# Evacuating the Gram products from PSUM: one whole-bank copy per step, alternating between ScalarE and VectorE, with pads cleared in PSUM and the warm-up moved to a ring bank

A Trainium2 kernel in raw Bass, reviewed for correctness before it was run.

## The reference

~~~python
import numpy as np
import jax
import jax.numpy as jnp
def _softmax(x, axis=-1):
    return jax.nn.softmax(x, axis=axis)
def _gelu(x):
    return jax.nn.gelu(x, approximate=True)
def _silu(x):
    return jax.nn.silu(x)
def _sigmoid(x):
    return jax.nn.sigmoid(x)
def _layernorm(x, axis=-1, eps=1e-05):
    m = jnp.mean(x, axis=axis, keepdims=True)
    v = jnp.var(x, axis=axis, keepdims=True)
    return (x - m) / jnp.sqrt(v + eps)
def _scatter_add(tgt, idx, src, axis=0):
    return tgt.at[idx].add(src)
def _segment_sum(src, seg, n):
    return jax.ops.segment_sum(src, seg, n)
kernel_name = 'mk_dlrm_tower_d1_rec_r8_ae7144'
def setup_inputs(seed: int=0):
    np.random.seed(seed)
    _w = jnp.asarray
    def _rec_inputs():
        import jax
        import jax.numpy as jnp
        _tk = jax.random.key(seed)
        ids = jnp.stack([jax.random.randint(jax.random.fold_in(_tk, 200 + f), (2048,), 0, v, jnp.int32) for f, v in enumerate([1250, 1250, 1000, 125000, 12500, 1000, 1250, 1250, 12500, 1250, 1000, 1250, 1000, 1000, 1000, 1000, 1250, 1250, 12500, 1000, 1250, 12500, 1250, 1000, 12500, 1000])], axis=1)
        tbl_0 = 0.05 * jax.random.normal(jax.random.fold_in(_tk, 500 + 0), (1250, 128), jnp.float32)
        tbl_1 = 0.05 * jax.random.normal(jax.random.fold_in(_tk, 500 + 1), (1250, 128), jnp.float32)
        tbl_2 = 0.05 * jax.random.normal(jax.random.fold_in(_tk, 500 + 2), (1000, 128), jnp.float32)
        tbl_3 = 0.05 * jax.random.normal(jax.random.fold_in(_tk, 500 + 3), (125000, 128), jnp.float32)
        tbl_4 = 0.05 * jax.random.normal(jax.random.fold_in(_tk, 500 + 4), (12500, 128), jnp.float32)
        tbl_5 = 0.05 * jax.random.normal(jax.random.fold_in(_tk, 500 + 5), (1000, 128), jnp.float32)
        tbl_6 = 0.05 * jax.random.normal(jax.random.fold_in(_tk, 500 + 6), (1250, 128), jnp.float32)
        tbl_7 = 0.05 * jax.random.normal(jax.random.fold_in(_tk, 500 + 7), (1250, 128), jnp.float32)
        tbl_8 = 0.05 * jax.random.normal(jax.random.fold_in(_tk, 500 + 8), (12500, 128), jnp.float32)
        tbl_9 = 0.05 * jax.random.normal(jax.random.fold_in(_tk, 500 + 9), (1250, 128), jnp.float32)
        tbl_10 = 0.05 * jax.random.normal(jax.random.fold_in(_tk, 500 + 10), (1000, 128), jnp.float32)
        tbl_11 = 0.05 * jax.random.normal(jax.random.fold_in(_tk, 500 + 11), (1250, 128), jnp.float32)
        tbl_12 = 0.05 * jax.random.normal(jax.random.fold_in(_tk, 500 + 12), (1000, 128), jnp.float32)
        tbl_13 = 0.05 * jax.random.normal(jax.random.fold_in(_tk, 500 + 13), (1000, 128), jnp.float32)
        tbl_14 = 0.05 * jax.random.normal(jax.random.fold_in(_tk, 500 + 14), (1000, 128), jnp.float32)
        tbl_15 = 0.05 * jax.random.normal(jax.random.fold_in(_tk, 500 + 15), (1000, 128), jnp.float32)
        tbl_16 = 0.05 * jax.random.normal(jax.random.fold_in(_tk, 500 + 16), (1250, 128), jnp.float32)
        tbl_17 = 0.05 * jax.random.normal(jax.random.fold_in(_tk, 500 + 17), (1250, 128), jnp.float32)
        tbl_18 = 0.05 * jax.random.normal(jax.random.fold_in(_tk, 500 + 18), (12500, 128), jnp.float32)
        tbl_19 = 0.05 * jax.random.normal(jax.random.fold_in(_tk, 500 + 19), (1000, 128), jnp.float32)
        tbl_20 = 0.05 * jax.random.normal(jax.random.fold_in(_tk, 500 + 20), (1250, 128), jnp.float32)
        tbl_21 = 0.05 * jax.random.normal(jax.random.fold_in(_tk, 500 + 21), (12500, 128), jnp.float32)
        tbl_22 = 0.05 * jax.random.normal(jax.random.fold_in(_tk, 500 + 22), (1250, 128), jnp.float32)
        tbl_23 = 0.05 * jax.random.normal(jax.random.fold_in(_tk, 500 + 23), (1000, 128), jnp.float32)
        tbl_24 = 0.05 * jax.random.normal(jax.random.fold_in(_tk, 500 + 24), (12500, 128), jnp.float32)
        tbl_25 = 0.05 * jax.random.normal(jax.random.fold_in(_tk, 500 + 25), (1000, 128), jnp.float32)
        _rk = jax.random.fold_in(_tk, 7)
        r_dense_features = -0.000292821 + 1.00034 * jax.random.normal(jax.random.fold_in(_rk, 101), (2048, 128), jnp.float32)
        W_top1 = 0.0405887 * jax.random.normal(jax.random.fold_in(_tk, 801), (607, 512), jnp.float32)
        W_top2 = 0.0441942 * jax.random.normal(jax.random.fold_in(_tk, 802), (512, 256), jnp.float32)
        W_top3 = 0.0625 * jax.random.normal(jax.random.fold_in(_tk, 803), (256, 1), jnp.float32)
        b_top1 = jnp.zeros((512,), jnp.float32)
        b_top2 = jnp.zeros((256,), jnp.float32)
        return (r_dense_features, ids, tbl_0, tbl_1, tbl_2, tbl_3, tbl_4, tbl_5, tbl_6, tbl_7, tbl_8, tbl_9, tbl_10, tbl_11, tbl_12, tbl_13, tbl_14, tbl_15, tbl_16, tbl_17, tbl_18, tbl_19, tbl_20, tbl_21, tbl_22, tbl_23, tbl_24, tbl_25, W_top1, b_top1, W_top2, b_top2, W_top3)
    r_dense_features, ids, tbl_0, tbl_1, tbl_2, tbl_3, tbl_4, tbl_5, tbl_6, tbl_7, tbl_8, tbl_9, tbl_10, tbl_11, tbl_12, tbl_13, tbl_14, tbl_15, tbl_16, tbl_17, tbl_18, tbl_19, tbl_20, tbl_21, tbl_22, tbl_23, tbl_24, tbl_25, W_top1, b_top1, W_top2, b_top2, W_top3 = _rec_inputs()
    def _L0_rec_setup():
        import jax, jax.numpy as jnp
        import numpy as np
        F = 26
        _TRIU_I, _TRIU_J = np.triu_indices(F + 1, k=1)
        key = jax.random.key(seed)
        k1, k2 = jax.random.split(key)
        B, D = (4096, 128)
        dense_features = jax.random.normal(k1, (B, D), dtype=jnp.float32)
        sparse_features = jax.random.normal(k2, (B, F, D), dtype=jnp.float32)
        return {'dense_features': dense_features, 'sparse_features': sparse_features}
    _L0_rec_all = _L0_rec_setup()
    _L0_rec_in = {k: v for k, v in _L0_rec_all.items() if k in ()}
    del _L0_rec_all
    return {'r_dense_features': r_dense_features, 'ids': ids, 'tbl_0': tbl_0, 'tbl_1': tbl_1, 'tbl_2': tbl_2, 'tbl_3': tbl_3, 'tbl_4': tbl_4, 'tbl_5': tbl_5, 'tbl_6': tbl_6, 'tbl_7': tbl_7, 'tbl_8': tbl_8, 'tbl_9': tbl_9, 'tbl_10': tbl_10, 'tbl_11': tbl_11, 'tbl_12': tbl_12, 'tbl_13': tbl_13, 'tbl_14': tbl_14, 'tbl_15': tbl_15, 'tbl_16': tbl_16, 'tbl_17': tbl_17, 'tbl_18': tbl_18, 'tbl_19': tbl_19, 'tbl_20': tbl_20, 'tbl_21': tbl_21, 'tbl_22': tbl_22, 'tbl_23': tbl_23, 'tbl_24': tbl_24, 'tbl_25': tbl_25, 'W_top1': W_top1, 'b_top1': b_top1, 'W_top2': W_top2, 'b_top2': b_top2, 'W_top3': W_top3}
def reference(r_dense_features, ids, tbl_0, tbl_1, tbl_2, tbl_3, tbl_4, tbl_5, tbl_6, tbl_7, tbl_8, tbl_9, tbl_10, tbl_11, tbl_12, tbl_13, tbl_14, tbl_15, tbl_16, tbl_17, tbl_18, tbl_19, tbl_20, tbl_21, tbl_22, tbl_23, tbl_24, tbl_25, W_top1, b_top1, W_top2, b_top2, W_top3):
    import jax
    import jax.numpy as jnp
    def _L0_rec_ref(dense_features, sparse_features):
        import jax, jax.numpy as jnp
        import numpy as np
        F = 26
        _TRIU_I, _TRIU_J = np.triu_indices(F + 1, k=1)
        combined = jnp.concatenate([dense_features[:, None, :], sparse_features], axis=1)
        interactions = jnp.einsum('bfd,bgd->bfg', combined, combined)
        interactions_flat = interactions[:, _TRIU_I, _TRIU_J]
        return jnp.concatenate([dense_features, interactions_flat], axis=1)
    e = jnp.stack([tbl_0[ids[:, 0]], tbl_1[ids[:, 1]], tbl_2[ids[:, 2]], tbl_3[ids[:, 3]], tbl_4[ids[:, 4]], tbl_5[ids[:, 5]], tbl_6[ids[:, 6]], tbl_7[ids[:, 7]], tbl_8[ids[:, 8]], tbl_9[ids[:, 9]], tbl_10[ids[:, 10]], tbl_11[ids[:, 11]], tbl_12[ids[:, 12]], tbl_13[ids[:, 13]], tbl_14[ids[:, 14]], tbl_15[ids[:, 15]], tbl_16[ids[:, 16]], tbl_17[ids[:, 17]], tbl_18[ids[:, 18]], tbl_19[ids[:, 19]], tbl_20[ids[:, 20]], tbl_21[ids[:, 21]], tbl_22[ids[:, 22]], tbl_23[ids[:, 23]], tbl_24[ids[:, 24]], tbl_25[ids[:, 25]]], axis=1)
    z = _L0_rec_ref(r_dense_features, e)
    z = z.reshape(z.shape[0], -1)
    h = jnp.concatenate([z, r_dense_features], axis=1)
    h = jnp.maximum(h @ W_top1 + b_top1, 0.0)
    h = jnp.maximum(h @ W_top2 + b_top2, 0.0)
    y = h @ W_top3
    return y
_drawn_inputs = setup_inputs
def setup_inputs(seed=0):
    import zlib
    import numpy as np
    out = dict(_drawn_inputs(seed))
    spreads = {'b_top1': (0.0, 0.1), 'b_top2': (0.0, 0.1)}
    factors = {}
    for name, (base, spread) in spreads.items():
        noise = np.random.default_rng([zlib.crc32(name.encode()), seed]).standard_normal(out[name].shape)
        drawn = base * np.exp(spread * noise) if base else spread * noise
        out[name] = jnp.asarray(drawn.astype(out[name].dtype))
    for name, factor in factors.items():
        out[name] = (out[name] * factor).astype(out[name].dtype)
    return out
~~~

## The kernel before

This version passed the check below.

~~~python
from contextlib import ExitStack
import concourse.bass as bass
from concourse import mybir
F32 = mybir.dt.float32
F32R = mybir.dt.float32r
I32 = mybir.dt.int32
U32 = mybir.dt.uint32
ALU = mybir.AluOpType
ACT = mybir.ActivationFunctionType
P = 128
LOOKUP_TABLES = [2, 5, 10, 12, 13, 14, 15, 19, 23, 25]
ROWS = 45
GROUP = 8
def build(nc, aps, out):
    ids = aps["ids"]
    B, NTAB = ids.shape
    D = aps["r_dense_features"].shape[1]
    assert D == P
    F = NTAB + 1
    NA = F - 1
    H1 = aps["W_top1"].shape[1]
    H2 = aps["W_top2"].shape[1]
    PAIRS = F * (F - 1) // 2
    TILE = P
    T = 2
    BS = T * TILE
    NB = B // BS
    NTILE = B // TILE
    NL = len(LOOKUP_TABLES)
    GATHER_TABLES = [f for f in range(NTAB) if f not in LOOKUP_TABLES]
    NG = len(GATHER_TABLES)
    VP = 125
    KT = aps[f"tbl_{LOOKUP_TABLES[0]}"].shape[0] // VP
    assert all(aps[f"tbl_{f}"].shape[0] == VP * KT for f in LOOKUP_TABLES)
    VP16 = VP // 16 * 16
    CH = 2
    SLOTS = 3
    KC = KT // CH
    QUAD = 4
    QW = 32
    NI = BS // QUAD
    STEPS = 4
    GROUPS_STEP = NI // STEPS
    K_PAIR = [(k, min(P, PAIRS - k)) for k in range(0, PAIRS, P)]
    KX = len(K_PAIR)
    NU = 4
    COUPLES_OF = [range(NA // 2 * b // NU, NA // 2 * (b + 1) // NU) for b in range(NU)]
    assert max(len(c) for c in COUPLES_OF) <= 4
    PAIR0 = [F * a - a * (a + 1) // 2 for a in range(F)]
    XGROUPS = [list(range(g, min(g + 4, NG + 1))) for g in range(0, NG + 1, 4)]
    NX = len(XGROUPS)
    RING = 4
    IDS_SLOTS = 3
    WARM_UP = 16
    assert (NL, NX, H1 // P, H2 // P, NG % GROUP) == (10, 5, 4, 2, 0)
    def stages():
        def lookups(n, *tables):
            for m in tables:
                if n < NB:
                    yield "lookup", n, m, 0
        def rows(n, t, *groups):
            for g in groups:
                if n < NB:
                    yield "rows", n, t, g
        def layer(stage, n, *blocks):
            for b in blocks:
                if n >= 0:
                    yield stage, n, b, 0
        yield from lookups(0, *range(NL - 2))
        yield from rows(0, 0, 0, 1)
        yield from lookups(0, NL - 2)
        yield from rows(0, 0, 2, 3, 4)
        yield from lookups(0, NL - 1)
        for n in range(NB):
            yield "products", n, 0, 0
            yield from lookups(n + 1, 0)
            yield from layer("layer1", n - 1, 0)
            yield from lookups(n + 1, 1)
            yield from layer("layer1", n - 1, 1)
            yield from lookups(n + 1, 2)
            yield "products", n, 1, 0
            if n == 0:
                yield from lookups(n + 1, 3)
            yield from rows(n, 1, 0, 1)
            yield from layer("layer1", n - 1, 2)
            if n > 0:
                yield from lookups(n + 1, 3)
            yield from rows(n, 1, 2, 3)
            yield from layer("layer1", n - 1, 3)
            yield from rows(n, 1, 4)
            yield from lookups(n + 1, 4)
            if n == NB - 1:
                yield from layer("layer2", n - 1, 0)
            yield "products", n, 2, 0
            yield from lookups(n + 1, 5)
            if n < NB - 1:
                yield from layer("layer2", n - 1, 0)
            yield from lookups(n + 1, 6)
            yield from layer("layer2", n - 1, 1)
            yield from lookups(n + 1, 7)
            if n < NB - 1:
                yield from layer("layer3", n - 1, 0)
            yield "products", n, 3, 0
            if n == NB - 1:
                yield from layer("layer3", n - 1, 0)
            yield from lookups(n + 1, 8)
            yield from layer("unblock", n, 0, 1)
            yield from rows(n + 1, 0, 0, 1)
            yield from layer("unblock", n, 2, 3)
            yield from rows(n + 1, 0, 2, 3, 4)
            yield from lookups(n + 1, 9)
            yield from layer("pairs", n, 0, 1, 2)
        yield from layer("layer1", NB - 1, 0, 1, 2, 3)
        yield from layer("layer2", NB - 1, 0, 1)
        yield from layer("layer3", NB - 1, 0)
    RING_STAGES = ("rows", "lookup", "unblock", "pairs", "layer1", "layer2", "layer3")
    USE = {}
    for stage in stages():
        if stage[0] in RING_STAGES:
            USE[stage] = len(USE)
    def filled(*stage):
        return USE[stage] + 1
    def emptied(*stage):
        return USE[stage] % RING, USE[stage] // RING + 1
    def rows_on_vector(t, g):
        return g == 1 or (t, g) == (1, 3)
    def unblock_on_vector(b):
        return b % 2 == 1
    FROM_RAW = [0, 2, 4, 6]
    LO_ON_VECTOR = [m for m in range(NL) if m not in FROM_RAW] + FROM_RAW[:2]
    LO_ON_GPSIMD = FROM_RAW[2:]
    FIRST_GROUPS_BEHIND = {1: 0, 2: 3, 3: 6, 4: 9}
    with ExitStack() as ctx:
        def sb(name, shape, dt=F32):
            return ctx.enter_context(nc.sbuf_tensor(name, shape, dt))
        def sem(name):
            return ctx.enter_context(nc.semaphore(name))
        ident = sb("ident", [P, P])
        ids_all = sb("ids_all", [P, NTILE, NTAB], I32)
        ids_spread = sb("ids_spread", [P, IDS_SLOTS, BS], I32)
        vrow_i = sb("vrow_i", [VP, KT], I32)
        vrow = sb("vrow", [VP, KT])
        table_hi = sb("table_hi", [VP, NL, KT, D], F32R)
        table_lo = sb("table_lo", [VP, NL, KT, D], F32R)
        onehot = sb("onehot", [VP, SLOTS, KC, BS], F32R)
        rows = sb("rows", [P, ROWS, D])
        dense = sb("dense", [P, 2, D])
        XT = sb("xt", [D, 2, BS, F])
        A = sb("A", [P, NA, NI])
        pairs_and_more = sb("pairs_and_more", [NI + 1, QUAD, PAIRS])
        x_dense = sb("x_dense", [P, 2, BS])
        x = sb("x", [P, KX, BS])
        h1 = sb("h1", [P, H1 // P, BS])
        w1 = sb("w1", [P, 1 + KX, H1])
        w2 = sb("w2", [P, H1 // P, H2])
        w3 = sb("w3", [P, H2 // P])
        b1 = sb("b1", [P, H1 // P])
        b2 = sb("b2", [P, H2 // P])
        h2 = x[:, 0:H2 // P, :]
        pairs = pairs_and_more[0:NI]
        beside_pairs = pairs_and_more[NI:].rearrange("p j x -> p (j x)")
        y_row = beside_pairs[:, 0:BS]
        IDS_ROWS = BS // D
        IDS0 = ROWS - NL * IDS_ROWS
        def ids_place(u):
            if u < NL:
                place = rows[:, IDS0 + IDS_ROWS * u:IDS0 + IDS_ROWS * (u + 1), :]
                return place.rearrange("p k d -> p (k d)").bitcast(I32)
            return ids_spread[:, (u - NL) % IDS_SLOTS, :]
        W = KT * D
        h1_flat, w1_flat, w2_flat = (t[:].rearrange("p k s -> p (k s)") for t in (h1, w1, w2))
        late_xt = XT[:, 1].rearrange("p s f -> p (s f)")
        raw_place = dict(zip(FROM_RAW, [h1_flat[:, 0:W], w1_flat[:, 0:W], w1_flat[:, W:2 * W], w2_flat[:, 0:W]]))
        for i, m in enumerate(m for m in range(NL) if m not in FROM_RAW):
            raw_place[m] = late_xt[:, i * W:(i + 1) * W]
        raw = [raw_place[m][0:VP].rearrange("p (k d) -> p k d", k=KT) for m in range(NL)]
        w1_again = w2_flat[:, 0:H1]
        ring = ctx.enter_context(nc.psum_tensor("ring", [P, RING, 512], F32))
        idb = ctx.enter_context(nc.psum_tensor("idb", [P, 2, 512], F32))
        gram = ctx.enter_context(nc.psum_tensor("gram", [P, 2, 512], F32))
        ids_landed = sem("ids_landed")
        first_ids_landed = [sem(f"first_ids_landed{m}") for m in range(NL)]
        ids_spread_landed = [sem(f"ids_spread_landed{q}") for q in range(IDS_SLOTS)]
        idb_ready = sem("idb_ready")
        rows_landed = [[sem(f"rows_landed{q}_{u}") for u in range(NG // GROUP)] for q in range(3)]
        dense_landed = [sem(f"dense_landed{q}") for q in range(2)]
        raw_landed = [sem(f"raw_landed{m}") for m in range(NL)]
        w1_landed = sem("w1_landed")
        weights_landed = sem("weights_landed")
        const_ready = sem("const_ready")
        vrow_ready = sem("vrow_ready")
        pads_cleared = sem("pads_cleared")
        hi_ready = sem("hi_ready")
        lo_by_vector = sem("lo_by_vector")
        lo_by_gpsimd = sem("lo_by_gpsimd")
        w1_ready = sem("w1_ready")
        onehot_ready = sem("onehot_ready")
        chunk_used = sem("chunk_used")
        ring_filled = sem("ring_filled")
        ring_emptied = [sem(f"ring_emptied{q}") for q in range(RING)]
        gram_ready = sem("gram_ready")
        gram_act = sem("gram_act")
        gram_dve = sem("gram_dve")
        y_stored = sem("y_stored")
        block = ctx.enter_context(nc.Block())
        def lo_ready(m):
            if m in LO_ON_GPSIMD:
                return lo_by_gpsimd, LO_ON_GPSIMD.index(m) + 1
            return lo_by_vector, LO_ON_VECTOR.index(m) + 1
        def product_views(n, s, j):
            dst = A[QW * j:QW * j + F, :, s * GROUPS_STEP:(s + 1) * GROUPS_STEP].rearrange("b a g -> b g a")
            src = gram[QW * j:QW * j + F, s % 2, 0:GROUPS_STEP * NA].rearrange("b (g a) -> b g a", a=NA)
            return dst, src
        def unblocked_views(b, ps):
            for i, u in enumerate(COUPLES_OF[b]):
                for a, p0 in ((2 * u, 0), (2 * u + 1, NI)):
                    blk = ps[p0:p0 + NI, i * P:(i + 1) * P].rearrange("p (j b) -> p j b", j=QUAD)
                    yield pairs[:, :, PAIR0[a]:PAIR0[a] + NA - a], blk[:, :, a + 1:F]
        def rows_view(n, t, g):
            f0, f1 = XGROUPS[g][0], XGROUPS[g][-1] + 1
            return XT[:, n % 2, t * TILE:(t + 1) * TILE, f0:f1].rearrange("d s f -> d f s")
        @block.sync
        def _(sp):
            def spread_ids(u):
                if u >= NL + IDS_SLOTS:
                    sp.wait_ge(idb_ready, u - IDS_SLOTS + 1)
                n, m = divmod(u, NL)
                f = LOOKUP_TABLES[m]
                src = aps["ids_t"][f:f + 1, n * BS:(n + 1) * BS].to_broadcast([P, BS])
                sp.dma_start(ids_place(u), src).then_inc(
                    first_ids_landed[u] if u < NL else ids_spread_landed[(u - NL) % IDS_SLOTS], 16)
            def load_raw(m):
                src = aps[f"tbl_{LOOKUP_TABLES[m]}"].rearrange("(p k) d -> p k d", k=KT)
                for part in (slice(0, VP16), slice(VP16, VP)):
                    sp.dma_start(raw[m][part], src[part]).then_inc(raw_landed[m], 16)
            def load_dense(k):
                if k >= 2:
                    sp.wait_ge(ring_filled, filled("rows", (k - 2) // T, (k - 2) % T, 0))
                sp.dma_start(dense[:, k % 2], aps["r_dense_features"][k * TILE:(k + 1) * TILE, :]).then_inc(
                    dense_landed[k % 2], 16)
            sp.dma_start(ids_all[:], ids.rearrange("(t p) f -> p t f", p=P)).then_inc(ids_landed, 16)
            for m in range(NL):
                spread_ids(m)
                load_raw(m)
            load_dense(0)
            load_dense(1)
            for u in range(NL, NL + IDS_SLOTS):
                spread_ids(u)
            W1, W2 = aps["W_top1"], aps["W_top2"]
            def load_weights():
                for m in FROM_RAW[1:]:
                    sp.wait_ge(*lo_ready(m))
                sp.dma_start(w1[:, 0], W1[0:D, :]).then_inc(w1_landed, 16)
                sp.dma_start(w1_again, W1[D + PAIRS:2 * D + PAIRS, :]).then_inc(w1_landed, 16)
                for k, (k0, w) in enumerate(K_PAIR):
                    sp.dma_start(w1[0:w, 1 + k], W1[D + k0:D + k0 + w, :]).then_inc(weights_landed, 16)
                with nc.allow_non_contiguous_dma(reason="biases and W3: a few hundred single values, once"):
                    sp.dma_start(w3[:], aps["W_top3"].rearrange("(k p) o -> p (k o)", p=P)).then_inc(weights_landed, 16)
                    sp.dma_start(b1[:], aps["b_top1"].rearrange("(n p) -> p n", p=P)).then_inc(weights_landed, 16)
                    sp.dma_start(b2[:], aps["b_top2"].rearrange("(n p) -> p n", p=P)).then_inc(weights_landed, 16)
            def load_w2():
                sp.wait_ge(w1_ready, 1)
                sp.dma_start(w2[:], W2.rearrange("(k p) n -> p k n", p=P)).then_inc(weights_landed, 16)
            for stage, n, a, b in stages():
                u = n * NL + a + 2 + IDS_SLOTS
                if stage == "lookup" and NL + IDS_SLOTS <= u < NB * NL:
                    spread_ids(u)
                if stage == "rows" and b == 0 and n * T + a + 2 < NTILE:
                    load_dense(n * T + a + 2)
                if (stage, n, a) == ("lookup", 1, 3):
                    load_weights()
                if (stage, n, a) == ("lookup", 1, 7):
                    load_w2()
        @block.gpsimd
        def _(pool):
            def lower_part(m):
                pool.wait_ge(hi_ready, m + 1)
                pool.tensor_tensor(table_lo[:, m], raw[m], table_hi[:, m].bitcast(F32), ALU.subtract).then_inc(
                    lo_by_gpsimd, 1)
            def wait_for_turn(group):
                if group in FIRST_GROUPS_BEHIND:
                    pool.wait_ge(ring_filled, filled("lookup", 0, FIRST_GROUPS_BEHIND[group], 0))
                elif group > 0:
                    pool.wait_ge(gram_ready, group - 4)
            def gathers(k):
                for g, f in enumerate(GATHER_TABLES):
                    i = k * NG + g
                    if g % GROUP == 0:
                        wait_for_turn(i // GROUP)
                    u, first = divmod(i - IDS0, IDS_ROWS)
                    if 0 <= u < NL and first == 0:
                        pool.wait_ge(idb_ready, u + 1)
                    if i >= ROWS and (i == ROWS or bank_of(i - ROWS) != bank_of(i - ROWS - 1)):
                        pool.wait_ge(ring_filled, filled("rows", *bank_of(i - ROWS)))
                    pool.indirect_dma_start(
                        rows[:, i % ROWS, :], None, aps[f"tbl_{f}"],
                        bass.IndirectOffsetOnAxis(ap=ids_all[:, k, f:f + 1].bitcast(U32), axis=0),
                    ).then_inc(rows_landed[k % 3][g // GROUP], 16)
            def bank_of(i):
                k, g = divmod(i, NG)
                return k // T, k % T, (1 + g) // 4
            pool.iota(vrow_i[:], pattern=[[1, KT]], base=0, channel_multiplier=KT).then_inc(const_ready, 1)
            pool.memset(ident[:], 0.0).then_inc(const_ready, 1)
            pool.wait_ge(const_ready, 2)
            pool.affine_select(out=ident[:], in_=ident[:], compare_op=ALU.not_equal, fill=1.0, base=0,
                               pattern=[[-1, P]], channel_multiplier=1).then_inc(const_ready, 1)
            pool.wait_ge(ids_landed, 16)
            for k in range(NTILE):
                gathers(k)
                if k == T - 1:
                    for m in LO_ON_GPSIMD:
                        lower_part(m)
        @block.tensor
        def _(pe):
            def claim(*stage):
                u = USE[stage]
                if u >= RING:
                    pe.wait_ge(ring_emptied[u % RING], u // RING)
                return ring[:, u % RING, :]
            def wait_emptied(*stage):
                place, count = emptied(*stage)
                pe.wait_ge(ring_emptied[place], count)
            def lookup(n, m):
                ps = claim("lookup", n, m, 0)[:, 0:BS]
                u = n * NL + m
                from_raw = n == 0 and m in FROM_RAW
                if from_raw:
                    pe.wait_ge(raw_landed[m], 32)
                elif n == (m in FROM_RAW):
                    pe.wait_ge(*lo_ready(m))
                for c in range(CH):
                    pe.wait_ge(onehot_ready, CH * u + c + 1)
                    for k in range(KC):
                        chosen = onehot[:, (CH * u + c) % SLOTS, k, :]
                        first, final = c == 0 and k == 0, c == CH - 1 and k == KC - 1
                        if from_raw:
                            last = pe.matmul(ps, raw[m][:, c * KC + k, :], chosen.bitcast(F32), start=first, stop=final)
                        else:
                            pe.matmul(ps, table_hi[:, m, c * KC + k, :], chosen, start=first, stop=False)
                            last = pe.matmul(ps, table_lo[:, m, c * KC + k, :], chosen, start=False, stop=final)
                    last.then_inc(chunk_used if c < CH - 1 else ring_filled, 1)
            def gathered_first_for(g):
                groups_of = [{(row - 1) // GROUP for row in bank if row} for bank in XGROUPS]
                return sorted(groups_of[g] - set().union(*groups_of[:g]))
            def transpose_rows(n, t, g):
                k = n * T + t
                if g == 0:
                    pe.wait_ge(dense_landed[k % 2], 16 * (k // 2 + 1))
                for u in gathered_first_for(g):
                    pe.wait_ge(rows_landed[k % 3][u], 16 * GROUP * (k // 3 + 1))
                ps = claim("rows", n, t, g)
                for i, row in enumerate(XGROUPS[g]):
                    src = rows[:, (k * NG + row - 1) % ROWS, :] if row else dense[:, k % 2, :]
                    last = pe.transpose(ps[:, i * P:(i + 1) * P], src, ident[:])
                last.then_inc(ring_filled, 1)
            def products(n, s):
                step = n * STEPS + s
                if s == 0:
                    wait_emptied("lookup", n, NL - 1, 0)
                if s % 2 == 0:
                    wait_emptied("rows", n, s // 2, NX - 2)
                    wait_emptied("rows", n, s // 2, NX - 1)
                if step >= 2:
                    pe.wait_ge(gram_act, step - 1)
                    pe.wait_ge(gram_dve, step - 1)
                for g in range(GROUPS_STEP):
                    for j in range(QUAD):
                        sample = XT[:, n % 2, (s * GROUPS_STEP + g) * QUAD + j, :]
                        last = pe.matmul(gram[QW * j:QW * j + F, s % 2, g * NA:(g + 1) * NA], sample, sample[:, 0:NA],
                                         start=True, stop=True)
                last.then_inc(gram_ready, 1)
            def unblock(n, b):
                if b == 0:
                    pe.wait_ge(gram_act, (n + 1) * STEPS)
                    pe.wait_ge(gram_dve, (n + 1) * STEPS)
                ps = claim("unblock", n, b, 0)
                for i, u in enumerate(COUPLES_OF[b]):
                    couple = A[:, 2 * u:2 * u + 2, :].rearrange("p a g -> p (a g)")
                    last = pe.transpose(ps[:, i * P:(i + 1) * P], couple, ident[:])
                last.then_inc(ring_filled, 1)
            def transpose_pairs(n, k):
                if k == 0:
                    wait_emptied("unblock", n, NU - 2, 0)
                    wait_emptied("unblock", n, NU - 1, 0)
                k0, w = K_PAIR[k]
                ps = claim("pairs", n, k, 0)
                for j in range(QUAD):
                    last = pe.transpose(ps[0:w, j * NI:(j + 1) * NI], pairs[:, j, k0:k0 + w], ident[0:NI, 0:NI])
                last.then_inc(ring_filled, 1)
            def layer1(n, b):
                if b == 0:
                    if n == 0:
                        pe.wait_ge(w1_ready, 1)
                        pe.wait_ge(weights_landed, 16 * N_WEIGHTS)
                    wait_emptied("pairs", n, KX - 1, 0)
                ps = claim("layer1", n, b, 0)[:, 0:BS]
                pe.matmul(ps, w1[:, 0, b * P:(b + 1) * P], x_dense[:, n % 2, :], start=True, stop=False)
                for k, (k0, w) in enumerate(K_PAIR):
                    last = pe.matmul(ps, w1[0:w, 1 + k, b * P:(b + 1) * P], x[0:w, k, :], start=False, stop=(k == KX - 1))
                last.then_inc(ring_filled, 1)
            def layer2(n, b):
                if b == 0:
                    wait_emptied("layer1", n, H1 // P - 1, 0)
                ps = claim("layer2", n, b, 0)
                for k in range(H1 // P):
                    last = pe.matmul(ps[:, 0:BS], w2[:, k, b * P:(b + 1) * P], h1[:, k, :], start=(k == 0),
                                     stop=(k == H1 // P - 1))
                last.then_inc(ring_filled, 1)
            def layer3(n):
                wait_emptied("layer2", n, H2 // P - 1, 0)
                ps = claim("layer3", n, 0, 0)
                for k in range(H2 // P):
                    last = pe.matmul(ps[0:1, 0:BS], w3[:, k:k + 1], h2[:, k, :], start=(k == 0), stop=(k == H2 // P - 1))
                last.then_inc(ring_filled, 1)
            pe.wait_ge(const_ready, 3)
            for _ in range(WARM_UP):
                pe.transpose(gram[:, 0, 0:P], ident[:], ident[:])
            pe.wait_ge(pads_cleared, 1)
            for stage, n, a, b in stages():
                if stage == "lookup":
                    lookup(n, a)
                elif stage == "rows":
                    transpose_rows(n, a, b)
                elif stage == "products":
                    products(n, a)
                elif stage == "unblock":
                    unblock(n, a)
                elif stage == "pairs":
                    transpose_pairs(n, a)
                elif stage == "layer1":
                    layer1(n, a)
                elif stage == "layer2":
                    layer2(n, a)
                elif stage == "layer3":
                    layer3(n)
        @block.scalar
        def _(act):
            def bank(*stage):
                act.wait_ge(ring_filled, filled(*stage))
                return ring[:, USE[stage] % RING, :]
            def left(*stage):
                return ring_emptied[emptied(*stage)[0]]
            def upper_part(m):
                act.wait_ge(raw_landed[m], 32)
                act.copy(table_hi[:, m], raw[m]).then_inc(hi_ready, 1)
            def lay_out_ids(u):
                if u < NL:
                    act.wait_ge(first_ids_landed[u], 16)
                else:
                    act.wait_ge(ids_spread_landed[(u - NL) % IDS_SLOTS], 16 * ((u - NL) // IDS_SLOTS + 1))
                if u >= 2:
                    act.wait_ge(onehot_ready, CH * (u - 1))
                act.copy(idb[:, u % 2, 0:BS], ids_place(u)).then_inc(idb_ready, 1)
            def store_lookup(n, m):
                ps = bank("lookup", n, m, 0)
                act.copy(XT[:, n % 2, :, 1 + NG + m], ps[:, 0:BS]).then_inc(left("lookup", n, m, 0), 1)
            def store_rows(n, t, g):
                ps = bank("rows", n, t, g)
                if g == 0:
                    beat = x_dense[:, n % 2].rearrange("d (j i) -> d j i", j=QUAD)
                    act.copy(beat[:, :, t * (NI // T):(t + 1) * (NI // T)], ps[:, 0:P].rearrange("d (i j) -> d j i", j=QUAD))
                f = len(XGROUPS[g])
                act.copy(rows_view(n, t, g), ps[:, 0:f * P].rearrange("d (f s) -> d f s", f=f)).then_inc(
                    left("rows", n, t, g), 1)
            def store_products(n, s):
                act.wait_ge(gram_ready, n * STEPS + s + 1)
                act.copy(*product_views(n, s, 2))
                act.copy(*product_views(n, s, 3)).then_inc(gram_act, 1)
            def store_unblocked(n, b):
                ps = bank("unblock", n, b, 0)
                for dst, src in unblocked_views(b, ps):
                    last = act.copy(dst, src)
                last.then_inc(left("unblock", n, b, 0), 1)
            def store_pairs(n, k):
                w = K_PAIR[k][1]
                ps = bank("pairs", n, k, 0)
                act.copy(x[0:w, k, :], ps[0:w, 0:BS]).then_inc(left("pairs", n, k, 0), 1)
            def store_layer(stage, n, b, h_next, bias):
                ps = bank(stage, n, b, 0)
                act.activation(h_next[:, b, :], ps[:, 0:BS], ACT.Relu, bias=bias[:, b:b + 1]).then_inc(left(stage, n, b, 0), 1)
            def store_y(n):
                ps = bank("layer3", n, 0, 0)
                if n:
                    act.wait_ge(y_stored, 16 * n)
                act.copy(y_row.rearrange("o (i j) -> o j i", j=QUAD),
                         ps[0:1, 0:BS].rearrange("o (j i) -> o j i", j=QUAD)).then_inc(left("layer3", n, 0, 0), 1)
                place, count = emptied("layer3", n, 0, 0)
                act.wait_ge(ring_emptied[place], count)
                act.dma_start(out[n * BS:(n + 1) * BS, :].rearrange("s o -> o s"), y_row).then_inc(y_stored, 16)
            act.wait_ge(const_ready, 3)
            act.copy(x[:, 0, 0:P], ident[:])
            act.wait_ge(pads_cleared, 1)
            for m in (0, 1):
                lay_out_ids(m)
                upper_part(m)
            for stage, n, a, b in stages():
                if stage == "lookup":
                    if n * NL + a + 2 < NB * NL:
                        lay_out_ids(n * NL + a + 2)
                    if n == 0 and a + 2 < NL:
                        upper_part(a + 2)
                    store_lookup(n, a)
                elif stage == "rows" and not rows_on_vector(a, b):
                    store_rows(n, a, b)
                elif stage == "products":
                    store_products(n, a)
                elif stage == "unblock" and not unblock_on_vector(a):
                    store_unblocked(n, a)
                elif stage == "pairs":
                    store_pairs(n, a)
                elif stage == "layer1":
                    store_layer(stage, n, a, h1, b1)
                elif stage == "layer2":
                    store_layer(stage, n, a, h2, b2)
                elif stage == "layer3":
                    store_y(n)
            act.wait_ge(y_stored, 16 * NB)
        @block.vector
        def _(dve):
            def lower_part(m):
                dve.wait_ge(hi_ready, m + 1)
                dve.tensor_tensor(table_lo[:, m], raw[m], table_hi[:, m].bitcast(F32), ALU.subtract).then_inc(
                    lo_by_vector, 1)
            def one_hot(u, *chunks):
                dve.wait_ge(idb_ready, u + 1)
                for c in chunks:
                    v, d = divmod(CH * u + c - SLOTS, CH)
                    if v >= 0 and d < CH - 1:
                        dve.wait_ge(chunk_used, v * (CH - 1) + d + 1)
                    elif v >= 0:
                        dve.wait_ge(ring_filled, filled("lookup", v // NL, v % NL, 0))
                    dve.tensor_tensor(onehot[:, (CH * u + c) % SLOTS],
                                      idb[0:VP, u % 2, 0:BS].unsqueeze(1).to_broadcast([VP, KC, BS]),
                                      vrow[:, c * KC:(c + 1) * KC].unsqueeze(2).to_broadcast([VP, KC, BS]),
                                      ALU.is_equal).then_inc(onehot_ready, 1)
            def store_products(n, s):
                dve.wait_ge(gram_ready, n * STEPS + s + 1)
                dve.tensor_copy(*product_views(n, s, 0))
                dve.tensor_copy(*product_views(n, s, 1)).then_inc(gram_dve, 1)
            def store_rows(n, t, g):
                dve.wait_ge(ring_filled, filled("rows", n, t, g))
                place, _ = emptied("rows", n, t, g)
                f = len(XGROUPS[g])
                dve.tensor_copy(rows_view(n, t, g),
                                ring[:, place, 0:f * P].rearrange("d (f s) -> d f s", f=f)).then_inc(ring_emptied[place], 1)
            def store_unblocked(n, b):
                dve.wait_ge(ring_filled, filled("unblock", n, b, 0))
                place, _ = emptied("unblock", n, b, 0)
                for dst, src in unblocked_views(b, ring[:, place, :]):
                    last = dve.tensor_copy(dst, src)
                last.then_inc(ring_emptied[place], 1)
            dve.memset(A[:], 0.0).then_inc(pads_cleared, 1)
            dve.wait_ge(const_ready, 1)
            dve.tensor_copy(vrow[:], vrow_i[:]).then_inc(vrow_ready, 1)
            dve.wait_ge(vrow_ready, 1)
            one_hot(0, 0, 1)
            for stage, n, a, b in stages():
                if stage == "lookup":
                    u = n * NL + a + 1
                    if u < NB * NL:
                        one_hot(u, 0)
                        if u < NL and u not in FROM_RAW:
                            lower_part(u)
                        elif u >= NL and u - NL in FROM_RAW[:2]:
                            lower_part(u - NL)
                        one_hot(u, 1)
                    if (n, a) == (1, 5):
                        dve.wait_ge(w1_landed, 32)
                        dve.tensor_tensor(w1[:, 0], w1[:, 0], w1_again, ALU.add).then_inc(w1_ready, 1)
                elif stage == "rows" and rows_on_vector(a, b):
                    store_rows(n, a, b)
                elif stage == "unblock" and unblock_on_vector(a):
                    store_unblocked(n, a)
                elif stage == "products":
                    store_products(n, a)
N_WEIGHTS = 7
_OUTS = [((2048, 1), 'float32')]
_INS = (["r_dense_features", "ids"] + [f"tbl_{i}" for i in range(26)]
        + ["W_top1", "b_top1", "W_top2", "b_top2", "W_top3"])
def w1_order():
    ntab, d = 26, P
    nf = ntab + 1
    feature_of = [0] + [f + 1 for f in range(ntab) if f not in LOOKUP_TABLES] + [f + 1 for f in LOOKUP_TABLES]
    row_of = {ab: d + i for i, ab in enumerate((a, b) for a in range(nf) for b in range(a + 1, nf))}
    pair_rows = [row_of[tuple(sorted((feature_of[a], feature_of[b])))] for a in range(nf) for b in range(a + 1, nf)]
    return list(range(d)) + pair_rows + list(range(d + len(pair_rows), 2 * d + len(pair_rows)))
def kernel(**inputs):
    import numpy as np
    import concourse.bacc as bacc
    from concourse import mybir as mb
    from concourse.bass_utils import run_bass_kernel_spmd
    nc = bacc.Bacc("TRN2", target_bir_lowering=False, num_devices=1)
    arrays, aps = {}, {}
    laid_out = {name: inputs[name] for name in _INS}
    laid_out["ids_t"] = np.asarray(inputs["ids"]).T
    laid_out["W_top1"] = np.asarray(inputs["W_top1"])[w1_order()]
    for name in laid_out:
        a = np.ascontiguousarray(laid_out[name])
        arrays[f"in_{name}"] = a
        aps[name] = nc.dram_tensor(f"in_{name}", a.shape, mb.dt.from_np(a.dtype), kind="ExternalInput").ap()
    shape, dtype = _OUTS[0]
    out = nc.dram_tensor("out_y", shape, mb.dt.from_np(np.dtype(dtype)), kind="ExternalOutput").ap()
    build(nc, aps, out)
    r = run_bass_kernel_spmd(nc, [arrays], core_ids=[0])
    return r.results[0]["out_y"]
~~~

## The change

Each product step leaves four quadrant blocks of 27 rows in one `gram` bank, and these were drained by four narrow copies, two on ScalarE and two on VectorE. The new version drains the whole bank with a single 128-partition copy. ScalarE takes the even steps and VectorE the odd ones, so each engine owns one bank and issues a quarter as many copy instructions over a pair of steps. The five pad rows per quadrant are now copied too, so `gram` is zeroed once instead of `A`, and the warm-up transposes move to the last `ring` bank to leave those zeros alone.

~~~diff
--- before.py
+++ after.py
@@ -206,12 +206,11 @@
         def lo_ready(m):
             if m in LO_ON_GPSIMD:
                 return lo_by_gpsimd, LO_ON_GPSIMD.index(m) + 1
             return lo_by_vector, LO_ON_VECTOR.index(m) + 1
-        def product_views(n, s, j):
-            dst = A[QW * j:QW * j + F, :, s * GROUPS_STEP:(s + 1) * GROUPS_STEP].rearrange("b a g -> b g a")
-            src = gram[QW * j:QW * j + F, s % 2, 0:GROUPS_STEP * NA].rearrange("b (g a) -> b g a", a=NA)
-            return dst, src
+        def product_views(s):
+            dst = A[:, :, s * GROUPS_STEP:(s + 1) * GROUPS_STEP].rearrange("p a g -> p g a")
+            return dst, gram[:, s % 2, 0:GROUPS_STEP * NA].rearrange("p (g a) -> p g a", a=NA)
         def unblocked_views(b, ps):
             for i, u in enumerate(COUPLES_OF[b]):
                 for a, p0 in ((2 * u, 0), (2 * u + 1, NI)):
                     blk = ps[p0:p0 + NI, i * P:(i + 1) * P].rearrange("p (j b) -> p j b", j=QUAD)
@@ -360,20 +359,19 @@
                 if s % 2 == 0:
                     wait_emptied("rows", n, s // 2, NX - 2)
                     wait_emptied("rows", n, s // 2, NX - 1)
                 if step >= 2:
-                    pe.wait_ge(gram_act, step - 1)
-                    pe.wait_ge(gram_dve, step - 1)
+                    pe.wait_ge(gram_act if s % 2 == 0 else gram_dve, step // 2)
                 for g in range(GROUPS_STEP):
                     for j in range(QUAD):
                         sample = XT[:, n % 2, (s * GROUPS_STEP + g) * QUAD + j, :]
                         last = pe.matmul(gram[QW * j:QW * j + F, s % 2, g * NA:(g + 1) * NA], sample, sample[:, 0:NA],
                                          start=True, stop=True)
                 last.then_inc(gram_ready, 1)
             def unblock(n, b):
                 if b == 0:
-                    pe.wait_ge(gram_act, (n + 1) * STEPS)
-                    pe.wait_ge(gram_dve, (n + 1) * STEPS)
+                    pe.wait_ge(gram_act, (n + 1) * STEPS // 2)
+                    pe.wait_ge(gram_dve, (n + 1) * STEPS // 2)
                 ps = claim("unblock", n, b, 0)
                 for i, u in enumerate(COUPLES_OF[b]):
                     couple = A[:, 2 * u:2 * u + 2, :].rearrange("p a g -> p (a g)")
                     last = pe.transpose(ps[:, i * P:(i + 1) * P], couple, ident[:])
@@ -413,9 +411,9 @@
                     last = pe.matmul(ps[0:1, 0:BS], w3[:, k:k + 1], h2[:, k, :], start=(k == 0), stop=(k == H2 // P - 1))
                 last.then_inc(ring_filled, 1)
             pe.wait_ge(const_ready, 3)
             for _ in range(WARM_UP):
-                pe.transpose(gram[:, 0, 0:P], ident[:], ident[:])
+                pe.transpose(ring[:, RING - 1, 0:P], ident[:], ident[:])
             pe.wait_ge(pads_cleared, 1)
             for stage, n, a, b in stages():
                 if stage == "lookup":
                     lookup(n, a)
@@ -463,10 +461,9 @@
                 act.copy(rows_view(n, t, g), ps[:, 0:f * P].rearrange("d (f s) -> d f s", f=f)).then_inc(
                     left("rows", n, t, g), 1)
             def store_products(n, s):
                 act.wait_ge(gram_ready, n * STEPS + s + 1)
-                act.copy(*product_views(n, s, 2))
-                act.copy(*product_views(n, s, 3)).then_inc(gram_act, 1)
+                act.copy(*product_views(s)).then_inc(gram_act, 1)
             def store_unblocked(n, b):
                 ps = bank("unblock", n, b, 0)
                 for dst, src in unblocked_views(b, ps):
                     last = act.copy(dst, src)
@@ -501,9 +498,9 @@
                         upper_part(a + 2)
                     store_lookup(n, a)
                 elif stage == "rows" and not rows_on_vector(a, b):
                     store_rows(n, a, b)
-                elif stage == "products":
+                elif stage == "products" and a % 2 == 0:
                     store_products(n, a)
                 elif stage == "unblock" and not unblock_on_vector(a):
                     store_unblocked(n, a)
                 elif stage == "pairs":
@@ -534,10 +531,9 @@
                                       vrow[:, c * KC:(c + 1) * KC].unsqueeze(2).to_broadcast([VP, KC, BS]),
                                       ALU.is_equal).then_inc(onehot_ready, 1)
             def store_products(n, s):
                 dve.wait_ge(gram_ready, n * STEPS + s + 1)
-                dve.tensor_copy(*product_views(n, s, 0))
-                dve.tensor_copy(*product_views(n, s, 1)).then_inc(gram_dve, 1)
+                dve.tensor_copy(*product_views(s)).then_inc(gram_dve, 1)
             def store_rows(n, t, g):
                 dve.wait_ge(ring_filled, filled("rows", n, t, g))
                 place, _ = emptied("rows", n, t, g)
                 f = len(XGROUPS[g])
@@ -548,9 +544,9 @@
                 place, _ = emptied("unblock", n, b, 0)
                 for dst, src in unblocked_views(b, ring[:, place, :]):
                     last = dve.tensor_copy(dst, src)
                 last.then_inc(ring_emptied[place], 1)
-            dve.memset(A[:], 0.0).then_inc(pads_cleared, 1)
+            dve.memset(gram[:], 0.0).then_inc(pads_cleared, 1)
             dve.wait_ge(const_ready, 1)
             dve.tensor_copy(vrow[:], vrow_i[:]).then_inc(vrow_ready, 1)
             dve.wait_ge(vrow_ready, 1)
             one_hot(0, 0, 1)
@@ -570,9 +566,9 @@
                 elif stage == "rows" and rows_on_vector(a, b):
                     store_rows(n, a, b)
                 elif stage == "unblock" and unblock_on_vector(a):
                     store_unblocked(n, a)
-                elif stage == "products":
+                elif stage == "products" and a % 2 == 1:
                     store_products(n, a)
 N_WEIGHTS = 7
 _OUTS = [((2048, 1), 'float32')]
 _INS = (["r_dense_features", "ids"] + [f"tbl_{i}" for i in range(26)]
~~~

## The check

The check is the build for the chip, then a run in the instruction-level simulator with its race detector on. The run must end, and the outputs must be finite and agree with the reference within bounds. The ways it can end:

A. it passes
B. a data race: two accesses to the same memory (SBUF, PSUM or DRAM) that nothing orders, a PSUM bank conflict among them
C. a semaphore race: a wait that different increments can meet, or an increment or clear that is not ordered with a wait and can change what the wait sees
D. deadlock or hang: instructions wait on each other for ever, whether the build finds the cycle, the simulator stops, or the run times out
E. NaN or inf turns up in an output or on the way
F. wrong values: finite, but they differ from the reference by more than the check allows
G. a read of memory that was never written or still holds another tile's data, or an access out of bounds
H. the build refuses the kernel: no space, an operand or instruction that the hardware rules do not allow, or a check of the builder such as low-precision accumulation
I. the chip stops the program with an error

## The review, before the run

**Semaphore counts (riskiest).** `STEPS` is 4, so `step % 2 == s % 2` and each bank keeps one reader for every n.
- ScalarE raises `gram_act` once per even step and VectorE raises `gram_dve` once per odd step, giving two of each per n.
- `pe.wait_ge(gram_act if s % 2 == 0 else gram_dve, step // 2)` must mean that step-2 has been drained.
- Step 2 waits for act 1 (step 0) and step 3 for dve 1 (step 1).
- Step 4 waits for act 2 (steps 0, 2) and step 5 for dve 2 (steps 1, 3).
- In `unblock`, `(n + 1) * STEPS // 2` parses as 2(n+1), which is every copy of batches 0..n on each engine.
- Each of these semaphores has one incrementing engine.

**Deadlock.** Every new wait is one of the old waits or implied by one. Both engines still follow `stages()` order, so no cycle is added.

**Ordering lost with the dropped waits.** PE no longer waits for both engines at every step, so other buffers might have leaned on that.
- `XT` tile 0, group 1 is stored by VectorE, while `products` waits only on groups 3 and 4, both ScalarE's. For n = 0, group 1 is ring use 9 and group 4 is use 13, in the same place, so `claim` waits for it. For later n, the order g0, g1, unblock 2, unblock 3, g2, g3 puts g3 four uses after g1, so `claim` again covers it.
- `pairs` waits on unblock 2 (ScalarE) and 3 (VectorE).
- `x_dense` is covered by the wait on the last pairs store, and `h1` by the wait on layer1 block 3.
- `raw` reuse goes through `lo_ready` and `ring_filled`; `idb` through `onehot_ready`. None of these depends on the gram semaphores.

**`gram` contents.** VectorE clears both banks, and `pe.wait_ge(pads_cleared, 1)` precedes every product. ScalarE also waits on `pads_cleared`, and VectorE's own reads follow through `gram_ready`.
- A matmul writes 27 partitions of each quadrant and leaves rows 27..31 holding zeros. The Trainium skill's PSUM page says that a starting matmul clears bits and not data, and that inactive partitions of a written quadrant keep their data.
- The earlier version already read columns whose bits later starts in the same bank had cleared, so such reads are accepted.
- The warm-up no longer puts the identity into `gram`, so the pads stay zero.

**Bank conflicts.** ScalarE reads only `gram` bank 0 and VectorE only bank 1. PE writes a bank only after its reader has finished. The memset touches only the two `gram` banks, while the warm-up is on `ring` place 3, whose first claim is `lookup(0, 3)`. That is the same engine, its chain begins with `start=first`, and its reader waits on `ring_filled`.

**`A`.** It is no longer cleared, but the four steps write columns 0..15, 16..31, 32..47 and 48..63 of all 26 rows on all 128 partitions. No byte stays unwritten when `unblock` transposes it.
- The two engines now write interleaved column ranges of one partition, and neither waits on the other's gram semaphore. The bytes are disjoint. `rows_view` already has both engines writing interleaved feature ranges of `XT` unordered, so the detector copes with this shape.
- Writes of n+1 follow `gram_ready`, which PE raises after `unblock(n, 3)` in its own order.

**Shapes.** The source is `[128, 16, 26]` from 416 contiguous columns, inside one bank's 512. The destination rearranges `p a g -> p g a` to the same shape. The (dst, src) order matches both copy calls.

**Numerics.** The values and products are unchanged. Only b < 27 is taken from each quadrant after the transpose, so zero pads never reach an output.

**Least trusted place.** `dve.memset(gram[:], 0.0)` is one write across two PSUM banks, 1024 fp32 per partition. The skill's limit of one bank per instruction is stated for matmul outputs, and fp32 meets the VectorE write rule. The pads' dependence on this single clear over all 32 steps is the other half of the same risk.

Chances: A 93%, B 2%, C 1%, D 0.5%, E 0.5%, F 1%, G 1%, H 0.9%, I 0.1%.

Forecast: A.

## The result

The version passed the check. It also gave the right result on a Trainium2 chip.

## An earlier try

An earlier version of this change failed with a data race:

~~~text
PsumBankConflict: PSUM bank conflict (core 0): Activation WRITE(idb) and the earlier PE WRITE(idb) both use PSUM bank 4, partitions 0-31, and nothing orders them: the earlier instruction is PE instruction #16 and engine Activation is only synchronized with PE instructions through #0. Two engines may not access one 2048-byte PSUM bank within the same 32-partition quadrant at the same time, reads included and whether or not their bytes overlap (here partitions 0-127 on PE and 0-127 on Activation): the bank is one single-ported RAM per partition and the hardware does not arbitrate. On trn2 the NEFF runs to completion and NRT reports TRAINIUM_NC_ERROR_TYPE_PSUM_COLLISION (NRT_EXEC_COMPLETED_WITH_ERR, code 1004), a colliding read can return corrupted data and a colliding Activation or DVE write is mostly dropped; measured for every pairing of a PE write, an Activation read or write and a DVE read or write in one block, clean across quadrants and across banks. Order the two with a semaphore wait, or put them on different banks. (neuron-cc's scheduler fences such pairs, in a pass concourse does not run; Tile serializes the accesses to each PSUM bank.)
[cut]
~~~

From that version to this one:

~~~diff
--- before.py
+++ after.py
@@ -412,7 +412,7 @@
                 last.then_inc(ring_filled, 1)
             pe.wait_ge(const_ready, 3)
             for _ in range(WARM_UP):
-                pe.transpose(idb[:, 0, 0:P], ident[:], ident[:])
+                pe.transpose(ring[:, RING - 1, 0:P], ident[:], ident[:])
             pe.wait_ge(pads_cleared, 1)
             for stage, n, a, b in stages():
                 if stage == "lookup":
~~~

## Which parts matter

Each of these was run through the same check:

- the change without its part at lines 364 to 375 (from `pe.wait_ge(gram_act, step - 1)`) of the kernel before: deadlocked ("DeadlockException: Deadlock detected! / simulate(): machine quiescent with 53 timeline(s) still parked — deadlock: /   core 0 I-128: parked on SemWait { wait: SyncWait { sync_type: semaphore, id: 144, ant_name: Some("ring_filled"), wait_mode: sem_ge_imm, wait_value: Some(32), wait_reg: None }, receive_overhead_ns: 0 }")
- the change without its part at lines 552 to 574 (from `dve.memset(A[:], 0.0).then_inc(pads_cleared, 1)`) of the kernel before: read memory that it had not written, or went out of bounds ("RuntimeError: Attempt to read data for psum tensor gram (id: 3) accessed memory that's partially uninitialized")

## Why

**Counts of `gram_act` and `gram_dve`.** Before the change both engines drained part of every step and each raised its semaphore once per step. Now ScalarE raises `gram_act` only on even steps and VectorE raises `gram_dve` only on odd ones.
- An even step t needs the even steps up to t-2 drained, which is t/2 increments. An odd step t needs (t-1)/2.
- `pe.wait_ge(gram_act if s % 2 == 0 else gram_dve, step // 2)` asks for exactly that. `STEPS` is 4, so the parity of `s` is the parity of `step`.
- In `unblock`, `(n + 1) * STEPS // 2` is 2(n+1), which is every copy of batches 0 to n on each engine.

The run that kept the old waits decides how strict this is: it deadlocked. In stage order PE reaches `products(0, 3)` before any `unblock`. There `step - 1` is 2, and `gram_dve` stands at 1 from step 1. VectorE's second increment follows its copy of step 3, behind a wait for `gram_ready` 4, and PE raises that only after the wait it is held in.

The printed waiter fits. Through `lookup(1, 7)` the ring has had 28 uses, and `filled("rows", 1, 0, 0)` is 32, so a wait on `ring_filled` at 32 cannot be met.

A wait that is too small, or the two semaphores swapped, would no longer itself ask that the reader of the bank PE writes has finished (not run).

**Pads in `gram`.** `product_views(s)` reads all 128 partitions, while each matmul writes 27 of its quadrant's 32. Rows 27 to 31 of each quadrant are written only by `dve.memset(gram[:], 0.0)`. PE waits for `pads_cleared` before its first stage.

The run that left this part out stopped on "accessed memory that's partially uninitialized" in `gram`. That part also holds VectorE's `a % 2 == 1` filter, but every copy waits for `gram_ready`, so the only unwritten bytes it could meet in `gram` are the pads, which only the memset would have filled.

**`A` without its memset.** The four steps write column ranges 0–15, 16–31, 32–47 and 48–63 on all 128 partitions and all 26 rows. The two waits in `unblock` cover both engines before the transposes read it. Without the wait on `gram_dve`, nothing would order VectorE's copy of step 3, columns 48–63, before the transposes (not run); its copy of step 1 was already waited for at step 3.

**Where the warm-up writes.** PE starts the warm-up after `const_ready` reaches 3. Nothing orders it against the memset of `gram`, which VectorE issues first with no wait. Keeping it in `gram` would therefore have left it unordered with the memset in `gram` bank 0 and could have left identity values in the pads (not run).

The earlier try moved it to `idb` and failed. ScalarE writes `idb` in `lay_out_ids(0)` after waits on `const_ready`, `pads_cleared` and a DMA semaphore. None of those is raised by PE, so nothing said that the warm-up had finished.

In `ring[:, RING - 1, 0:P]` the next writer is PE itself, since use 3 is `lookup(0, 3)`. No other engine touches that place until `ring_filled` reaches 4. Moving that one line is the whole difference between the failing try and the pass.

**Waits that were dropped.** PE no longer waits for both engines at every step. `XT` keeps its own orders through `wait_emptied` and `claim`. For tile 0 of batch 0, group 1 is use 9 and group 4 is use 13, the same place. For tile 1, the group 3 that `products` waits on is VectorE's own, and group 1 precedes it on that engine.

**Not settled.** No run separates the memset from the VectorE filter, or the product waits from the `unblock` waits. Nothing shown measures whether the version is faster.

## On a chip

The chip gave the right result, so little is left open for these inputs. A simulator pass alone leaves open the pads: the PSUM page of the Trainium skill says that a starting matmul leaves the data of unwritten partitions in place, but the kernel takes only b < 27 after the transpose, so a right output does not test that the pads stay zero.

## The review in hindsight

The forecast was right. The deciding step was counting increments per engine against `step // 2` and `(n + 1) * STEPS // 2` with real numbers; the run with the old waits deadlocked, and by the counts PE is held at step 3.

The second deciding step was asking who else touches the warm-up's bank. The review names the first claim of `ring` place 3, `lookup(0, 3)`, as the same engine and its reader as waiting on `ring_filled`. The failed try on `idb` broke on exactly that question.

The review also tied the whole-bank read to the clear of `gram` and named it the least trusted place; leaving that part out stopped the run.

One gap: under the dropped waits it works out `XT` tile 0 only. Tile 1 needs its own line, because `rows_on_vector` gives its group 3 to VectorE. The wait on `NX - 2` covers it directly, so the conclusion stands.

## What to carry to other kernels

When work moves from "both engines every step" to "one engine every other step", recount every wait on their semaphores: an old threshold can ask for an increment that lies behind the wait itself, as it did here. When a copy is widened to partitions that a matmul does not write, find the line that first writes them. When scratch work such as a warm-up moves to another PSUM bank, list that bank's next user on every engine and the increment that tells it the scratch work is done.
